# A change to a kernel

A Trainium2 kernel in raw Bass. Each change is traced through the code before it is run; then its result is given, and at the end why.

## The inputs

From the reference program:

~~~python
kernel_name = 'mk_decoder_preln_d2_seqx_r4_7cd703'
~~~

The reference program's inputs, by name, type and shape:

~~~text
x: float32 [16, 100, 256]
ctx_1024: float32 [16, 361, 256]
mask_BxSxS2_bk1: bool [16, 100, 361]
L0_attn_w_in: float32 [128, 256]
L0_attn_w_out: float32 [256, 128]
L0_attn_w_gate: float32 [256, 256]
L0_attn_b_gate: float32 [256]
L0_attn_log_decay: float32 [64]
L0_attn_frequency: float32 [64]
L0_attn_coupling: float32 [4, 16, 16]
L0_attn_w_mlp1: float32 [1024, 256]
L0_attn_b_mlp1: float32 [1024]
L0_attn_w_mlp2: float32 [256, 1024]
L0_attn_b_mlp2: float32 [256]
L0_attn_ln1_g: float32 [256]
L0_attn_ln1_b: float32 [256]
L0_attn_ln2_g: float32 [256]
L0_attn_ln2_b: float32 [256]
L0_xattn_Wq: float32 [256, 256]
L0_xattn_bq: float32 [256]
L0_xattn_Wk: float32 [256, 256]
L0_xattn_bk: float32 [256]
L0_xattn_Wv: float32 [256, 256]
L0_xattn_bv: float32 [256]
L0_xattn_Wo: float32 [256, 256]
L0_xattn_bo: float32 [256]
L0_ffn_group_centroids: float32 [8, 256]
L0_ffn_expert_centroids: float32 [32, 256]
L0_ffn_bias: float32 [32]
L0_ffn_wg: float32 [32, 256, 512]
L0_ffn_wu: float32 [32, 256, 512]
L0_ffn_wd: float32 [32, 512, 256]
L0_ffn_sg: float32 [256, 512]
L0_ffn_su: float32 [256, 512]
L0_ffn_sd: float32 [512, 256]
L1_attn_Wq: float32 [256, 256]
L1_attn_bq: float32 [256]
L1_attn_Wk: float32 [256, 256]
L1_attn_bk: float32 [256]
L1_attn_Wv: float32 [256, 256]
L1_attn_bv: float32 [256]
L1_attn_Wo: float32 [256, 256]
L1_attn_bo: float32 [256]
L1_xattn_Wq: float32 [256, 256]
L1_xattn_bq: float32 [256]
L1_xattn_Wk: float32 [256, 256]
L1_xattn_bk: float32 [256]
L1_xattn_Wv: float32 [256, 256]
L1_xattn_bv: float32 [256]
L1_xattn_Wo: float32 [256, 256]
L1_xattn_bo: float32 [256]
L1_ffn_gate_w: float32 [8, 256]
L1_ffn_gate_b: float32 [8]
L1_ffn_expert_bias: float32 [8]
L1_ffn_w1: float32 [8, 256, 1024]
L1_ffn_b1: float32 [8, 1024]
L1_ffn_w2: float32 [8, 1024, 256]
L1_ffn_b2: float32 [8, 256]
~~~

## The kernel

This version passes the check below. Parts that the changes do not touch are left out, as marked.

~~~python
from contextlib import contextmanager
import numpy as np
import concourse.bass as bass
from concourse import mybir
from concourse.alu_op_type import AluOpType as ALU
F32 = mybir.dt.float32
BF16 = mybir.dt.bfloat16
I32 = mybir.dt.int32
U32 = mybir.dt.uint32
U8 = mybir.dt.uint8
ACT = mybir.ActivationFunctionType
AX = mybir.AxisListType
P = 128
B, T, D = 16, 100, 256
G = 4
NG = B // G
GT = G * T
S2 = 361
H, DH = 16, 16
# ... lines 20 to 66 left out
BWIDTHS = [("ident_b", P), ("tile_diag", G * T), ("head_sel", H), ("before", T), ("ones_b", T)]
# ... lines 68 to 94 left out
def host_layout(inp):
# ... lines 96 to 99 left out
    def row(v):
        return np.broadcast_to(v[None, :], (P, v.shape[0]))
# ... lines 102 to 107 left out
    w_in_t = inp["L0_attn_w_in"].T
    bd = np.zeros((P, P), np.float32)
    for part in range(2):
        for h in range(4):
            at = part * NSTATE + 16 * h
            bd[at:at + 16, at:at + 16] = inp["L0_attn_coupling"][h]
    t = np.arange(T)
    keep = np.ones(T, np.float32)
    keep[[CHUNK - 1, T - 1]] = 0.0
    cos, sin = rope_tables()
    a = {
        "ident": np.eye(P, dtype=np.float32),
        "chunk_keep": np.tile(row(keep), (1, G)),
        "tidx": row(np.arange(CHUNK, dtype=np.float32)),
        "rot_sign": np.repeat(np.array([-1.0, 1.0], np.float32), NSTATE)[:, None],
        "freq": np.tile(inp["L0_attn_frequency"], 2)[:, None],
        "log_decay": np.tile(inp["L0_attn_log_decay"], 2)[:, None],
        "w_in": k_major(w_in_t), "w_in_swap": k_major(w_in_t[:, swap]),
        "w_gate": k_major(inp["L0_attn_w_gate"].T), "w_out": inp["L0_attn_w_out"].T,
        "coupling": bd, "coupling_swap": bd[:, swap],
        "ln1_g": col(inp["L0_attn_ln1_g"]), "ln1_b": col(inp["L0_attn_ln1_b"]),
        "ln2_g": col(inp["L0_attn_ln2_g"]), "ln2_b": col(inp["L0_attn_ln2_b"]),
        "b_gate_row": row(inp["L0_attn_b_gate"]),
        "w_mlp1": k_major(inp["L0_attn_w_mlp1"].T), "b_mlp1": col(inp["L0_attn_b_mlp1"]),
        "w_mlp2": k_major(inp["L0_attn_w_mlp2"].T), "b_mlp2_row": row(inp["L0_attn_b_mlp2"]),
        "rope_cos": cos, "rope_sin": sin,
        "centroids": rows_to(np.concatenate([inp["L0_ffn_expert_centroids"],
                                             inp["L0_ffn_group_centroids"]]), D),
        "f0_bias_row": row(inp["L0_ffn_bias"]),
        "f0_sg": k_major(inp["L0_ffn_sg"]), "f0_su": k_major(inp["L0_ffn_su"]),
        "f0_sd": k_major(inp["L0_ffn_sd"]), "iota_e": row(np.arange(E0, dtype=np.float32)),
        "f1_gate_w": k_major(inp["L1_ffn_gate_w"].T), "f1_gate_b_row": row(inp["L1_ffn_gate_b"]),
        "f1_ebias_row": row(inp["L1_ffn_expert_bias"]),
# ... lines 141 to 147 left out
    for x, name in (("x0", "L0_xattn"), ("x1", "L1_xattn")):
        for m in "qkvo":
            w, b = inp[f"{name}_W{m}"].T, inp[f"{name}_b{m}"]
# ... lines 151 to 155 left out
    for m in "qkvo":
        w, b = inp[f"L1_attn_W{m}"], inp[f"L1_attn_b{m}"]
# ... lines 158 to 167 left out
    bf = mybir.dt.np(BF16)
    big = np.zeros((P, G, T), np.float32)
    big[t, :, t] = 1.0
    head_sel = np.zeros((P, H), np.float32)
    for part in range(2):
        head_sel[SHIFT_ROW + part * H + np.arange(H), np.arange(H)] = 1.0
    before = np.zeros((P, T), np.float32)
    before[:T] = (t[:, None] < t[None, :])
    c = {"ident_b": np.eye(P), "tile_diag": big.reshape(P, -1), "head_sel": head_sel,
         "before": before, "ones_b": np.ones((P, T))}
    consts = np.concatenate([np.asarray(c[n], np.float32) for n, _ in BWIDTHS], axis=1).astype(bf)
    ctx = inp["ctx_1024"]
    return {
# ... lines 181 to 186 stand in the diff
        "wu": inp["L0_ffn_wu"].reshape(E0, KD, P, HID).transpose(0, 2, 1, 3),
        "wd": inp["L0_ffn_wd"].reshape(E0, HID // P, P, D).transpose(0, 2, 1, 3),
        "w1": inp["L1_ffn_w1"].reshape(E1, KD, P, FF).transpose(0, 2, 1, 3),
        "b1": inp["L1_ffn_b1"].reshape(E1, FF // P, P).transpose(0, 2, 1),
        "w2": inp["L1_ffn_w2"].reshape(E1, FF // P, P, D).transpose(0, 2, 1, 3),
        "b2": inp["L1_ffn_b2"],
    }
class Program:
    def __init__(self, nc, ins, out):
        self.nc = nc
        self.ins = ins
        self.out = out
# ... lines 199 to 202 left out
        self.k_stack = [dram("k_stack_0", [B, 6, P, 2, S2], BF16), dram("k_stack_1", [2, 6, P, B, T], BF16),
                        dram("k_stack_2", [B, 6, P, 2, S2], BF16)]
# ... lines 205 to 245 left out
    def sbuf(name, shape, dt=F32):
        cm = nc.sbuf_tensor(f"{label}_{name}", shape, dt)
        cms.append(cm)
        return cm.__enter__()
# ... lines 250 to 258 left out
def stage_setup(prog):
    nc = prog.nc
    with stage(nc, "setup") as (sem, sbuf, psum):
# ... lines 262 to 275 left out
        with nc.Block() as block:
# ... lines 277 to 283 left out
            def _(v):
# ... lines 285 to 304 left out
                for table, by_pos in ((prog.rot_cos, halfa), (prog.rot_sin, sn)):
                    view = table[:].rearrange("p (g t) -> p g t", g=G)
                    for at in (0, CHUNK):
                        width = min(CHUNK, T - at)
                        step(nc.vector.tensor_copy(
                            view[:, :, at:at + width],
                            by_pos[:, 0:width].unsqueeze(1).broadcast_to([P, G, width])))
# ... lines 312 to 352 left out
def stage_mixer(prog):
# ... lines 354 to 359 left out
    with stage(nc, "mixer") as (sem, sbuf, psum):
        x_in = sem("x_in")
# ... lines 362 to 373 left out
        g_base = sem("g_base")
# ... lines 375 to 402 left out
        ctx = [sbuf(f"ctx{s}", [P, KD, S2]) for s in range(2)]
        full = [sbuf(f"full{l}", [P, KD, S2]) for l in range(2)]
        rest = [sbuf(f"rest{l}", [P, KD, S2]) for l in range(2)]
        part = [sbuf(f"part{s}", [P, 3, KD, S2], BF16) for s in range(4)]
# ... lines 407 to 416 left out
        def run(engine, front, step):
            front(1)
            step(1, 2)
            with engine.Fori(2, NG) as i:
                step(i, i + 1)
            step(NG, None)
        def group(dram, n):
            return dram[bass.ds((n - 1) * G, G)].rearrange("g t d -> t g d")
        with nc.Block() as block:
            @block.sync
            def _(sp):
                def front(n):
                    earlier(sp, x_free, n)
                    sp.dma_start(xg[:], group(x_dram, n)).then_inc(x_in, 16)
# ... lines 431 to 452 left out
            def _(ve):
# ... lines 454 to 462 left out
                def moments(k, src, n):
# ... lines 464 to 467 left out
                    ve.sem_inc(v_apart, 1)
# ... lines 469 to 479 left out
                def front(n, between=None):
                    earlier(ve, pe_x2t, n)
                    ve.wait_ge(x_in, n * 16)
# ... lines 483 to 491 left out
                def step(n, n_next):
# ... lines 493 to 552 left out
                    ve.wait_ge(g_base, n)
# ... lines 554 to 561 left out
            def _(g):
# ... lines 563 to 569 left out
                def next_ctx(n, n_next, j):
                    if n_next is not None or j + 2 < G:
                        wait_unit(g, pe_key, n, 2 * j + 1)
                        g.sem_inc(g_apart, 1)
# ... lines 574 to 580 left out
                def step(n, n_next):
# ... lines 582 to 588 left out
                    nc.gpsimd.tensor_tensor(base[:], base[:],
                                            prog.w("b_mlp2_row")[0:T].unsqueeze(1).broadcast_to([T, G, D]),
                                            ALU.add).then_inc(g_base, 1)
# ... lines 592 to 650 left out
            def _(pe):
# ... lines 652 to 716 left out
                run(pe, lambda n: None, step)
def stage_queries(prog, layer):
# ... lines 719 to 725 left out
    NK = len(KINDS)
    STORED = KD * len(Q_PARTS) * 16
    with stage(nc, f"queries{layer}") as (sem, sbuf, psum):
        x_in, v_stat, g_rstd, v_norm = sem("x_in"), sem("v_stat"), sem("g_rstd"), sem("v_norm")
# ... lines 730 to 757 left out
        def run(engine, front, step):
            front(1)
            step(1, 2)
            with engine.Fori(2, NG) as i:
                step(i, i + 1)
            step(NG, None)
        def group(dram, n):
            return dram[bass.ds((n - 1) * G, G)].rearrange("g t d -> t g d")
        with nc.Block() as block:
            @block.sync
            def _(sp):
                def step(n, n_next):
                    if with_keys:
                        sp.wait_ge(a_xt, n)
                        sp.wait_ge(v_xt, n)
                        for k in range(KD):
                            sp.dma_start(prog.xn_t[bass.ds((n - 1) * G, G), :, k].rearrange("g p t -> p g t"),
                                         xt[:, k, :].rearrange("p (g t) -> p g t", g=G)).then_inc(xt_stored, 16)
                    for c, (_, stack, parts) in enumerate(KINDS):
                        sp.wait_ge(v_part3[c], n)
                        for m in range(KD):
                            for k, at, end, by in parts:
                                places = stack[m, at:end:by, :, bass.ds((n - 1) * G, G)].rearrange("g p b t -> p g (b t)")
                                sp.dma_start(places, part[c][:, k, m].unsqueeze(1).broadcast_to(places.shape)
                                             ).then_inc(stored[c], 16)
                with sp.Fori(1, NG + 1) as i:
                    sp.dma_start(xg[:, bass.ds((i - 1) * G, G), :], group(x_dram, i)).then_inc(x_in, 16)
                    sp.wait_ge(x_in, i * 16)
                    sp.sem_inc(landed, 1)
                run(sp, lambda n: None, step)
# ... lines 788 to 792 left out
            def _(ve):
                def x_of(n, j):
                    return xg[:, bass.ds(n * G + (j - G), 1), :].rearrange("t b d -> t (b d)")
                def moments(n):
                    ve.wait_ge(x_in, n * 16)
                    ve.sem_inc(v_apart, 1)
# ... lines 799 to 802 left out
                    ve.sem_inc(v_apart, 1)
# ... lines 804 to 819 left out
                def biased(n, c):
# ... lines 821 to 823 left out
                    for m in range(KD):
# ... lines 825 to 828 left out
                        for rot, (dst, table) in enumerate(((full[c], "rope_cos"), (turned[c], "rope_sin"))):
                            bias = prog.w(f"{name}_b{kind}" + ("_rot" if rot else ""))[:, m:m + 1]
                            ins = nc.vector.scalar_tensor_tensor(
                                dst[:, m, :].rearrange("p (g t) -> p g t", g=G),
                                banks_of(c, rot, m).rearrange("p (g t) -> p g t", g=G), bias,
                                prog.w(table).unsqueeze(1).broadcast_to([P, G, T]), ALU.add, ALU.mult)
# ... lines 835 to 869 left out
                run(ve, front, step)
# ... lines 871 to 878 left out
            def _(act):
# ... lines 880 to 894 left out
                run(act, turn, step)
            @block.tensor
            def _(pe):
# ... lines 898 to 920 left out
                run(pe, turn, step)
def stage_attention(prog, layer):
    nc = prog.nc
    name = ("x0", "s", "x1")[layer]
    masked = layer == 2
    NK = (S2, T, S2)[layer]
    x_dram, out_dram = prog.x[(1, 3, 4)[layer]], prog.x[(2, 4, 5)[layer]]
    v_src = prog.xn_t if layer == 1 else prog.ins["ctx_t"]
    NKT = -(-NK // P)
    KEYS = [(k * P, min(P, NK - k * P)) for k in range(NKT)]
    WIDE_Q, WIDE_K = (T, NK) if layer == 1 else (P, P)
    Q_SPAN = -(-((H // 2 - 1) * T + WIDE_Q) // 32) * 32
    K_SPAN = -(-((H // 2 - 1) * NK + NKT * WIDE_K) // 32) * 32
    M_SPAN = NKT * P
    HB = min(512 // NK, 4)
    NU = H // (2 * HB)
    NQ = H // G
    NPU = NQ * NKT
    HH = H // 2
    at_unit = {-(-(u + 1) * (NPU - (NKT > 1)) // NU) - 1: u for u in range(NU)}
# ... lines 941 to 946 stand in the diff
    with stage(nc, f"attn{layer}") as (sem, sbuf, psum):
# ... lines 948 to 955 stand in the diff
        a_shift = [pair(f"a_shift{h}_") for h in range(2)]
        pe_val, v_val = pair("pe_val"), pair("v_val")
        pe_prob, a_prob = pair("pe_prob"), pair("a_prob")
        pe_av = pair("pe_av")
        a_acc = pair("a_acc")
        pe_rows, v_rows, pe_turn, v_turn, pe_out, v_out = (
            pair(n) for n in ("pe_rows", "v_rows", "pe_turn", "v_turn", "pe_out", "v_out"))
        v_link = [pair(f"v_link{k}_") for k in range(6)]
        stored, out_free = pair("stored"), pair("out_free")
        consts_set = sem("consts_set")
        heads_set = sem("heads_set")
        g_order = sem("g_order")
        v_apart = sem("v_apart")
        q_sb = [sbuf(f"q{s}", [P, 2, Q_SPAN], BF16) for s in range(2)]
        k_sb = [sbuf(f"k{s}", [P, 2, K_SPAN], BF16) for s in range(2)]
        src = [sbuf(f"src{s}", [P, KD, NK]) for s in range(2)]
        xin = [sbuf(f"xin{s}", [T, D]) for s in range(2)]
        base = [sbuf(f"base{s}", [T, D]) for s in range(2)]
        xo = [sbuf(f"xo{s}", [T, D]) for s in range(2)]
        val = [sbuf(f"val{s}", [P, NKT, H, 2 * DH]) for s in range(2)]
        prob = sbuf("prob", [P, 2, NKT, GT])
        nmax = [sbuf(f"nmax{s}", [T, H]) for s in range(2)]
        split = [[sbuf(f"split{h}_{s}", [T, 2, H], BF16) for s in range(2)] for h in range(2)]
        acc = sbuf("acc", [P, GT])
        rden = sbuf("rden", [T, H])
        rows = sbuf("rows", [T, H, DH])
        turned = sbuf("turned", [P, KD, T])
# ... lines 983 to 988 stand in the diff
        ps_acc = psum("ps_acc", [P, 512])
        ps_misc = psum("ps_misc", [P, 512])
        ident, ident_b = prog.w("ident"), prog.c("ident_b")
        def by_head(tile, h, n):
            return tile[:, h, 0:HH * n].rearrange("p (h n) -> p h n", h=HH)
        def seq(s, n):
            return n * 2 + (s - 2)
        def run(engine, head, step, tail):
            head(0, 1, None)
            step(0, 1, None, 1)
            with engine.Fori(1, 7) as i:
                step(1, i, i, i + 1)
                step(0, i + 1, i, i + 1)
            step(1, 7, 7, 8)
            step(0, 8, 7, 8)
            step(1, 8, 8, None)
            tail(1, 8)
        with nc.Block() as block:
            @block.sync
            def _(sp):
                def load_half(s, n, h):
                    b = seq(s, n)
                    for dst, n_cols, stack, of_context in ((q_sb[s], T, prog.q_stack[layer], False),
                                                           (k_sb[s], NK, prog.k_stack[layer], layer != 1)):
                        rows_of = (stack[bass.ds(b, 1), :, :, h].rearrange("b g (d h) n -> (b g d) h n", h=HH)
                                   if of_context else
                                   stack[h, :, :, bass.ds(b, 1)].rearrange("g (d h) b t -> (g d) h (b t)", h=HH))
                        sp.dma_start(by_head(dst, h, n_cols)[0:SHIFT_ROW], rows_of).then_inc(half_in[h][s], 16)
                def load_src(s, n):
                    sp.dma_start(src[s][:], v_src[bass.ds(seq(s, n), 1)].rearrange("b p k n -> p (b k) n")
                                 ).then_inc(src_in[s], 16)
                def load_x(s, n):
                    sp.dma_start(xin[s][:], x_dram[bass.ds(seq(s, n), 1)].rearrange("b t d -> t (b d)")
                                 ).then_inc(x_in[s], 16)
# ... lines 1023 to 1028 stand in the diff
                                 ).then_inc(stored[s], 16)
                    sp.wait_ge(stored[s], n * 16)
                    sp.sem_inc(out_free[s], 1)
                def step(s, n, n_prev, n_next, more=True):
                    if more:
                        if masked:
                            sp.wait_ge(g_mask[s], n)
                            load_mask(s, n + 1)
                        sp.wait_ge(pe_val[s], n * NKT)
# ... lines 1038 to 1043 stand in the diff
                        store(1 - s, n_prev)
                    if more:
                        sp.wait_ge(pe_prob[s], n * NPU)
                        load_half(s, n + 1, 1)
                for s in range(2):
                    sp.sem_inc(out_free[s], 1)
# ... lines 1050 to 1055 stand in the diff
                step(0, 1, None, 1)
                with sp.Fori(1, 7) as i:
                    step(1, i, i, i + 1)
                    step(0, i + 1, i, i + 1)
                step(1, 7, 7, 8)
                step(0, 8, 7, 8, more=False)
                step(1, 8, 8, None, more=False)
                store(1, 8)
            @block.tensor
            def _(pe):
                def score_unit(s, n, u, n_cur):
                    if u == 0 or u == NU // 2:
                        pe.wait_ge(half_in[2 * u // NU][s], n * 32)
                    if u >= 2:
                        pe.wait_ge(v_max[s], n * NU - NU + u - 1)
                    elif n_cur is not None:
                        pe.wait_ge(v_val[1 - s], n_cur)
                    for j in range(2):
                        for hh in range(HB):
                            h = (u * 2 + j) * HB + hh
                            out = ps_score[0:WIDE_Q, (u % 2) * 2 + j, hh * NK:(hh + 1) * NK]
                            at_q, at_k = h % HH * T, h % HH * NK
                            ins = nc.tensor.matmul(out, q_sb[s][0:SHIFT_ROW, h // HH, at_q:at_q + WIDE_Q],
                                                   k_sb[s][0:SHIFT_ROW, h // HH, at_k:at_k + NK],
                                                   start=True, stop=True)
                    ins.then_inc(pe_score[s], 1)
                def values(s, n):
                    pe.wait_ge(src_in[s], n * 16)
                    for t, (at, rows_) in enumerate(KEYS):
                        if t % 2 == 0:
                            pe.wait_ge(v_max[s], n * NU - (1 if len(KEYS) > 2 and t < 2 else 0))
# ... lines 1087 to 1093 left out
                                        split[h][s][:].rearrange("t a h -> t (a h)"), ident_b[0:T, 0:T]
                                        ).then_inc(pe_shift[h][s], 1)
                def prob_unit(s, n, k, n_prev):
                    q4, t = k // NKT, k % NKT
                    at = KEYS[t][0]
                    if k == 0 and masked:
                        pe.wait_ge(g_mask[s], n)
                    if k % (NPU // 2) == 0:
                        if isinstance(n, int):
                            pe.wait_ge(heads_set, 4)
                        pe.wait_ge(a_shift[2 * k // NPU][s], n)
                    if k >= 2:
                        pe.wait_ge(a_prob[s], n * NPU - NPU + k - 1)
# ... lines 1107 to 1113 stand in the diff
                        h = q4 * G + j
# ... lines 1115 to 1122 stand in the diff
                        pe.wait_ge(v_val[s], n)
# ... lines 1124 to 1130 stand in the diff
                                                   prob[0:rows_, q4 % 2, t, j * T:(j + 1) * T],
                                                   start=(t == 0), stop=(t == NKT - 1))
                    ins.then_inc(pe_av[s], 1)
                def to_rows(s, n):
                    pe.wait_ge(a_acc[s], n)
                    for q4 in range(NQ):
                        ins = nc.tensor.transpose(ps_misc[0:T, q4 * P:(q4 + 1) * P], acc[:, q4 * T:(q4 + 1) * T], ident)
                    ins.then_inc(pe_rows[s], 1)
                def turn(s, n):
                    pe.wait_ge(v_rows[s], n)
                    for k in range(KD):
                        ins = nc.tensor.transpose(ps_misc[:, k * T:(k + 1) * T],
                                                  rows[:].rearrange("t h d -> t (h d)")[:, k * P:(k + 1) * P],
# ... lines 1144 to 1151 left out
                def head(s, n, n_cur):
# ... lines 1153 to 1156 left out
                def step(s, n, n_prev, n_next):
                    for k in range(NPU):
                        prob_unit(s, n, k, n_prev)
                        if k == LAST_AV and n_prev is not None:
                            weigh_values(1 - s, n_prev, NQ - 1, None)
                        if k in av_at:
                            weigh_values(s, n, av_at[k], n_prev)
                        if k == SHIFT_B:
                            pe.wait_ge(a_shift[0][s], n)
                            shift_rows(s, n, 1)
                        if n_prev is not None:
                            if k == ROWS:
                                pe.wait_ge(a_shift[1][s], n)
                                to_rows(1 - s, n_prev)
                            if k == TURN:
                                turn(1 - s, n_prev)
                            if k == OUT:
                                project(1 - s, n_prev)
                        if n_next is not None:
                            if k in at_unit:
                                score_unit(1 - s, n_next, at_unit[k], n)
                            if k == SHIFT_A:
                                if n_prev is not None:
                                    pe.wait_ge(v_out[1 - s], n_prev)
# ... lines 1181 to 1185 left out
                def tail(s, n):
                    weigh_values(s, n, NQ - 1, None)
                    pe.wait_ge(v_out[1 - s], n)
                    to_rows(s, n)
                    turn(s, n)
                    project(s, n)
                pe.wait_ge(consts_set, 1)
                run(pe, head, step, tail)
            @block.scalar
            def _(act):
                def shift_rows(s, n, h):
                    act.wait_ge(pe_shift[h][s], n)
                    nc.scalar.copy(by_head(q_sb[s], h, T)[SHIFT_ROW:P],
                                   ps_misc[:].bitcast(BF16)[SHIFT_ROW:P, 0:T].unsqueeze(1).broadcast_to([32, HH, T])
                                   ).then_inc(a_shift[h][s], 1)
                def head(s, n, _):
                    shift_rows(s, n, 0)
                def step(s, n, n_prev, n_next):
                    for k in range(NPU):
                        q4, t = k // NKT, k % NKT
                        rows_ = KEYS[t][1]
                        act.wait_ge(pe_prob[s], n * NPU - NPU + k + 1)
                        if t == 0:
                            if q4 >= 2:
                                act.wait_ge(pe_av[s], n * NQ - NQ + q4 - 1)
                            elif n_prev is not None:
                                act.wait_ge(pe_av[1 - s], n_prev * NQ + q4 - 1)
                        nc.scalar.activation(prob[0:rows_, q4 % 2, t, :], ps_prob[k % 2][0:rows_, 0:GT], ACT.Exp,
                                             scale=DH ** -0.5).then_inc(a_prob[s], 1)
                        if k == LAST_AV and n_prev is not None:
                            tail(1 - s, n_prev)
                        if k == SHIFT_B:
                            shift_rows(s, n, 1)
                        if k == SHIFT_A and n_next is not None:
                            shift_rows(1 - s, n_next, 0)
                def tail(s, n):
                    act.wait_ge(pe_av[s], n * NQ)
                    nc.scalar.copy(acc[:], ps_acc[:, 0:GT]).then_inc(a_acc[s], 1)
                for s in range(2):
                    for h in range(2):
                        nc.scalar.copy(by_head(k_sb[s], h, NK)[SHIFT_ROW:P],
                                       prog.c("head_sel")[SHIFT_ROW:P, h * HH:(h + 1) * HH].unsqueeze(2)
                                       .broadcast_to([32, HH, NK])).then_inc(heads_set, 1)
                run(act, head, step, tail)
            @block.vector
            def _(ve):
                def score_unit(s, n, u):
                    ve.wait_ge(pe_score[s], n * NU - NU + u + 1)
                    if masked:
                        if u == 0:
                            ve.wait_ge(g_mask[s], n)
                        ve.sem_inc(v_apart, 1)
                        for j in range(2):
                            h = u * 2 + j
                            ins = nc.vector.tensor_tensor_reduce(
                                masked_score[:, h % HH, :], ps_score[0:T, (u % 2) * 2 + j, 0:NK], mask[s][:, 0:NK], -1.0, -FLOOR,
# ... lines 1242 to 1251 left out
                def split_shift(s, n, h):
                    here = nmax[s][:, h * HH:(h + 1) * HH]
                    ve.wait_ge(v_max[s], n * NU - NU + (h + 1) * NU // 2)
                    nc.vector.tensor_copy(split[h][s][:, 0, h * HH:(h + 1) * HH], here).then_inc(v_link[2 + h][s], 1)
                    ve.wait_ge(v_link[2 + h][s], n)
                    nc.vector.tensor_tensor(split[h][s][:, 1, h * HH:(h + 1) * HH], here,
                                            split[h][s][:, 0, h * HH:(h + 1) * HH], ALU.subtract
                                            ).then_inc(v_split[h][s], 1)
                def values(s, n):
                    for t, (_, rows_) in enumerate(KEYS):
                        ve.wait_ge(pe_val[s], n * NKT - (NKT - 1 - t))
# ... lines 1263 to 1266 left out
                def to_rows(s, n):
# ... lines 1268 to 1271 left out
                    nc.vector.tensor_tensor(rows[:], heads[:, :, 0:DH], rden[:].unsqueeze(2).broadcast_to([T, H, DH]),
# ... lines 1273 to 1277 left out
                def project(s, n):
                    ve.wait_ge(g_base[s], n)
# ... lines 1280 to 1282 left out
                def head(s, n, _):
# ... lines 1284 to 1286 left out
                def step(s, n, n_prev, n_next):
                    for k in range(NPU):
                        if n_prev is not None:
                            if k == ROWS:
                                to_rows(1 - s, n_prev)
                            if k == TURN:
                                turn(1 - s, n_prev)
                            if k == OUT:
                                project(1 - s, n_prev)
# ... lines 1296 to 1300 left out
                def tail(s, n):
                    to_rows(s, n)
                    turn(s, n)
                    project(s, n)
                for s in range(2):
                    nc.vector.memset(val[s][:, :, :, DH:DH + 1], 1.0)
                    nc.vector.memset(val[s][:, :, :, DH + 1:], 0.0)
                    if layer != 1:
                        nc.vector.memset(q_sb[s][0:SHIFT_ROW, :, HH * T:], 0.0)
                        nc.vector.memset(k_sb[s][:, :, HH * NK:], 0.0)
                    if masked:
# ... lines 1312 to 1316 left out
                run(ve, head, step, tail)
            @block.gpsimd
            def _(g):
                def set_base(s, n, before):
                    if before is not None:
                        g.wait_ge(*before)
                    if not (isinstance(n, int) and n == 1):
                        g.wait_ge(v_out[s], n - 1)
                    g.wait_ge(x_in[s], n * 16)
                    nc.gpsimd.tensor_tensor(base[s][:], xin[s][:], prog.w(f"{name}_bo_row")[0:T], ALU.add
                                            ).then_inc(g_base[s], 1)
                def set_mask(s, n, n_prev, before):
                    if before is not None:
                        g.wait_ge(*before)
                    if n_prev is not None:
                        g.wait_ge(pe_prob[s], n_prev * NPU)
# ... lines 1333 to 1348 stand in the diff
    NKT = len(KEYS)
    HH = H // 2
    NU = HH
    NQ = H // G
    NPU = NQ * NKT
    NC_ = E0 + NGRP
    Q_WIDE = -(-((HH - 1) * T + P) // 32) * 32
    K_WIDE = -(-((HH - 1) * S2 + NKT * P) // 32) * 32
    SCORE_AT = {1: 0, 2: 1, 4: 2, 5: 3, 6: 4, 8: 5, 9: 6, 10: 7}
    AV_AT = {4: 0, 7: 1, 10: 2}
    LAST_AV, SHIFT_B, ROWS, TURN, OUT, SHIFT_A = 1, 2, 3, 5, 7, 9
    STATS, NORMAL, LOGITS, SOFTEN = 8, 11, 1, 8
    ROUTE_AT = (0, 2, 4, 6, 8, 10, 12, 14, 16, 20, 23, 25, 27, 29, 31, 33)
    HOT_PART, POS_PART = 8, 10
    def route_part(b, k):
        for m in range(NG - 1):
            at = (b - (G * m + G + 1)) * NPU + k - LOGITS - 1
# ... lines 1366 to 1370 left out
    with stage(nc, "cross0") as (sem, sbuf, psum):
        def pair(label):
            return [sem(f"{label}{s}") for s in range(2)]
        half_in = [pair(f"half_in{h}_") for h in range(2)]
        src_in, x_in = pair("src_in"), pair("x_in")
        g_base, pe_score, v_max = sem("g_base"), sem("pe_score"), sem("v_max")
        v_coarse, v_split, pe_shift, a_shift = (pair(n) for n in ("v_coarse", "v_split", "pe_shift", "a_shift"))
        pe_val, a_val, pe_prob, a_prob, pe_av, a_acc = (
            sem(n) for n in ("pe_val", "a_val", "pe_prob", "a_prob", "pe_av", "a_acc"))
# ... lines 1380 to 1387 left out
        rows_stored = pair("rows_stored")
# ... lines 1389 to 1395 left out
        w_in = [pair(f"w_in{k}_") for k in range(3)]
        rows_in, pe_turned, v_turned = pair("rows_in"), pair("pe_turned"), pair("v_turned")
        pe_pre = [pair(f"pe_pre{m}_") for m in range(NUP)]
        a_act = [pair(f"a_act{m}_") for m in range(NUP)]
        v_gated = [pair(f"v_gated{m}_") for m in range(NUP)]
        pe_sum, a_out, added = pair("pe_sum"), pair("a_out"), sem("added")
        q_sb = [sbuf(f"q{s}", [P, 2, Q_WIDE], BF16) for s in range(2)]
        k_sb = [sbuf(f"k{s}", [P, 2, K_WIDE], BF16) for s in range(2)]
        src = [sbuf(f"src{s}", [P, KD, S2]) for s in range(2)]
        xin = [sbuf(f"xin{s}", [T, D]) for s in range(2)]
        base = [sbuf(f"base{s}", [T, D]) for s in range(2)]
        val = [sbuf(f"val{s}", [P, NKT, H, 2 * DH]) for s in range(2)]
        prob = sbuf("prob", [P, 2, NKT, GT])
# ... lines 1409 to 1443 left out
        keep = sbuf("keep", [T, G, TOPK])
# ... lines 1445 to 1461 left out
        query_flat = [q_sb[s][:].rearrange("p h n -> p (h n)") for s in range(2)]
        val_flat = [val[s][:].rearrange("p k h d -> p (k h d)") for s in range(2)]
        prob_flat = prob[:].rearrange("p a k n -> p (a k n)")
# ... lines 1465 to 1478 left out
        def by_head(tile, h, n):
            return tile[:, h, 0:HH * n].rearrange("p (h n) -> p h n", h=HH)
# ... lines 1481 to 1485 left out
        with nc.Block() as block:
            @block.sync
            def _(sp):
                def load_half(b, h):
                    s = b % 2
                    sp.dma_start(by_head(q_sb[s], h, T)[0:SHIFT_ROW],
                                 prog.q_stack[0][h, :, :, b:b + 1].rearrange("g (d h) b t -> (g d) h (b t)", h=HH)
                                 ).then_inc(half_in[h][s], 16)
                    sp.dma_start(by_head(k_sb[s], h, S2)[0:SHIFT_ROW],
                                 prog.k_stack[0][b:b + 1, :, :, h].rearrange("b g (d h) n -> (b g d) h n", h=HH)
                                 ).then_inc(half_in[h][s], 16)
                def load_src(b):
                    sp.dma_start(src[b % 2][:], prog.ins["ctx_t"][b]).then_inc(src_in[b % 2], 16)
                def load_x(b):
                    sp.dma_start(xin[b % 2][:], prog.x[1][b]).then_inc(x_in[b % 2], 16)
# ... lines 1501 to 1517 left out
                for b in range(B):
                    if b + 2 < B:
                        sp.wait_ge(pe_val, NKT * (b + 1))
                        load_src(b + 2)
                        sp.wait_ge(g_base, b + 1)
                        load_x(b + 2)
                        sp.wait_ge(pe_prob, NPU * b + NPU // 2)
# ... lines 1525 to 1527 left out
                    if b + 2 < B:
                        sp.wait_ge(pe_prob, NPU * (b + 1))
# ... lines 1530 to 1535 left out
                sp.wait_ge(pe_prob, NPU * (B - 1))
                load_up(0)
                sp.wait_ge(pe_av, NQ * (B - 1))
                load_down(0)
                store_rows(B - 1)
                sp.wait_ge(pe_av, NQ * B)
# ... lines 1542 to 1558 left out
            def _(pe):
                def score_unit(b, u):
# ... lines 1561 to 1565 left out
                    elif b > 0:
                        pe.wait_ge(a_val, NKT * b)
                    for j in range(2):
                        h = 2 * u + j
                        at_q, at_k = h % HH * T, h % HH * S2
                        ins = nc.tensor.matmul(ps_score[:, (u % 2) * 2 + j, 0:S2],
                                               q_sb[s][0:SHIFT_ROW, h2, at_q:at_q + P],
                                               k_sb[s][0:SHIFT_ROW, h2, at_k:at_k + S2], start=True, stop=True)
                    ins.then_inc(pe_score, 1)
                def values(b):
                    s = b % 2
                    pe.wait_ge(src_in[s], 16 * (b // 2 + 1))
# ... lines 1578 to 1591 left out
                def prob_unit(b, k):
                    s, q4, t = b % 2, k // NKT, k % NKT
                    at, done = KEYS[t][0], b * NPU + k
                    if k % (NPU // 2) == 0:
                        pe.wait_ge(a_shift[2 * k // NPU], b + 1)
                    if done >= 2:
                        pe.wait_ge(a_prob, done - 1)
                    for j in range(G):
                        h = q4 * G + j
                        at_q, at_k = h % HH * T, h % HH * S2 + at
# ... lines 1602 to 1605 left out
                def weigh_values(b, q4):
                    if q4 == 0:
                        pe.wait_ge(a_val, NKT * (b + 1))
                        if b > 0:
                            pe.wait_ge(a_acc, b)
                    for t, (_, rows_) in enumerate(KEYS):
                        pe.wait_ge(a_prob, b * NPU + q4 * NKT + t + 1)
# ... lines 1613 to 1653 left out
                        nc.tensor.matmul(out, prog.c("before")[0:T, :], any_hot[:, j, :], start=True, stop=False)
# ... lines 1655 to 1808 left out
            def _(act):
                def exp(b, k):
                    q4, t = k // NKT, k % NKT
                    rows_ = KEYS[t][1]
                    act.wait_ge(pe_prob, b * NPU + k + 1)
                    if t == 0 and b * NQ + q4 >= 2:
                        act.wait_ge(pe_av, b * NQ + q4 - 1)
                    nc.scalar.activation(prob[0:rows_, q4 % 2, t, :], ps_prob[k % 2][0:rows_, 0:GT], ACT.Exp,
                                         scale=DH ** -0.5).then_inc(a_prob, 1)
                def keep_acc(b):
                    act.wait_ge(pe_av, NQ * (b + 1))
                    nc.scalar.copy(acc[:], ps_acc[:, 0:GT]).then_inc(a_acc, 1)
                def values(b):
                    for t, (_, rows_) in enumerate(KEYS):
                        act.wait_ge(pe_val, NKT * b + t + 1)
# ... lines 1824 to 1847 left out
                for s in range(2):
                    for h in range(2):
                        nc.scalar.copy(by_head(k_sb[s], h, S2)[SHIFT_ROW:P],
                                       prog.c("head_sel")[SHIFT_ROW:P, h * HH:(h + 1) * HH].unsqueeze(2)
                                       .broadcast_to([32, HH, S2])).then_inc(heads_set, 1)
# ... lines 1853 to 1907 left out
            def _(ve):
# ... lines 1909 to 1921 left out
                def split_shift(b, h):
                    here, into = nmax[b % 2][:, h * HH:(h + 1) * HH], split[h][b % 2]
                    ve.wait_ge(v_max, b * NU + (h + 1) * NU // 2)
                    nc.vector.tensor_copy(into[:, 0, h * HH:(h + 1) * HH], here).then_inc(v_coarse[h], 1)
# ... lines 1926 to 1935 left out
                def project(b):
                    ve.wait_ge(g_base, b + 1)
# ... lines 1938 to 1964 left out
                def route(m, part, bank):
# ... lines 1966 to 2006 left out
                    elif part == 6:
# ... lines 2008 to 2013 left out
                        nc.vector.tensor_tensor(gap[:], etop[:, :, 0:TOPK],
                                                etop[:, :, 0:1].broadcast_to([T, G, TOPK]), ALU.subtract).then_inc(v_gap, 1)
# ... lines 2016 to 2032 left out
                    elif part == POS_PART:
                        ve.wait_ge(pe_pos, m + 1)
                        nc.vector.tensor_tensor(
                            prod[:], hot[:],
                            bank[0:T, POS_COLS:POS_COLS + G * E0].rearrange("p (g e) -> p g e", g=G).unsqueeze(2)
                            .broadcast_to([T, G, TOPK, E0]), ALU.mult).then_inc(v_pos, 1)
# ... lines 2039 to 2078 left out
                def shared_out(m):
                    ve.wait_ge(pe_down, m + 1)
                    for h in range(2):
                        here = prog.x2[:, m * G + 2 * h:m * G + 2 * h + 2, :]
# ... lines 2083 to 2187 left out
            def _(g):
                def set_base(b):
                    if b >= 2:
                        g.wait_ge(v_out, b - 1)
                    g.wait_ge(x_in[b % 2], 16 * (b // 2 + 1))
                    nc.gpsimd.tensor_tensor(base[b % 2][:], xin[b % 2][:], bias_sum[:], ALU.add).then_inc(g_base, 1)
                    g.wait_ge(g_base, b + 1)
# ... lines 2195 to 2264 left out
def stage_route1(prog):
    nc = prog.nc
    x_dram = prog.x[5]
    with stage(nc, "route1") as (sem, sbuf, psum):
        x_in, v_stat, g_rstd, v_norm = sem("x_in"), sem("v_stat"), sem("g_rstd"), sem("v_norm")
# ... lines 2270 to 2305 left out
        def run(engine, front, step):
            front(1)
            step(1, 2)
            with engine.Fori(2, NG) as i:
                step(i, i + 1)
            step(NG, None)
        with nc.Block() as block:
            @block.sync
            def _(sp):
                with sp.Fori(1, NG + 1) as i:
                    sp.dma_start(xg[:, bass.ds((i - 1) * G, G), :],
                                 x_dram[bass.ds((i - 1) * G, G)].rearrange("g t d -> t g d")).then_inc(x_in, 16)
                    sp.wait_ge(x_in, i * 16)
                    sp.sem_inc(landed, 1)
# ... lines 2320 to 2339 left out
            def _(act):
                def front(n):
                    act.wait_ge(v_norm, n)
                    nc.scalar.copy(kept[:, bass.ds((n - 1) * G, G), :], xf[:]).then_inc(a_keep, 1)
# ... lines 2344 to 2371 left out
            def _(ve):
# ... lines 2373 to 2375 left out
                def moments(n):
                    ve.wait_ge(x_in, n * 16)
                    ve.sem_inc(v_apart, 1)
# ... lines 2379 to 2382 left out
                    ve.sem_inc(v_apart, 1)
# ... lines 2384 to 2398 left out
                def step(n, n_next):
                    used = [0]
                    def link(ins, apart=False):
# ... lines 2402 to 2404 left out
                        if apart:
                            ve.sem_inc(v_apart, 1)
# ... lines 2407 to 2419 left out
                    if n_next is not None:
# ... lines 2421 to 2424 left out
                        ve.sem_inc(v_apart, 1)
# ... lines 2426 to 2431 left out
                    nc.vector.tensor_tensor(
                        hot[:, bass.ds((n - 1) * G, G), :],
                        prog.w("iota_e")[0:T, 0:E1].unsqueeze(1).broadcast_to([T, G, E1]),
                        argf[:, :, 0:1].broadcast_to([T, G, E1]), ALU.is_equal).then_inc(v_hot, 1)
# ... lines 2436 to 2469 left out
def stage_experts1(prog):
# ... lines 2471 to 2474 left out
    with stage(nc, "experts1") as (sem, sbuf, psum):
        def pair(label):
            return [sem(f"{label}{s}") for s in range(2)]
# ... lines 2478 to 2496 left out
        def run(engine, body):
            body(1, False)
            with engine.Fori(2, ROUNDS) as i:
                body(i, False)
            body(ROUNDS, True)
        with nc.Block() as block:
# ... lines 2503 to 2522 left out
            def _(g):
                def body(n, last):
                    for s in range(2):
                        earlier(g, pe_xt[s], n)
                        g.dma_start(xe[s][:], prog.expert_in.rearrange("(c p) d -> c p d", p=P)
                                    [bass.ds(n * 2 + (s - 2), 1)].rearrange("c p d -> p (c d)")).then_inc(rows_in[s], 16)
# ... lines 2529 to 2606 left out
def stage_combine1(prog):
    nc = prog.nc
    with stage(nc, "combine1") as (sem, sbuf, psum):
        x_in, got_in = ([sem(f"{n}{k}") for k in range(NG)] for n in ("x_in", "got_in"))
# ... lines 2611 to 2613 left out
        with nc.Block() as block:
            @block.sync
            def _(sp):
                for k in range(NG):
                    here = slice(k * G, (k + 1) * G)
                    sp.dma_start(acc[:, here], prog.x[5][here].rearrange("g t d -> t g d")).then_inc(x_in[k], 16)
                for k in range(NG):
                    here = slice(k * G, (k + 1) * G)
                    sp.wait_ge(v_out, k + 1)
                    sp.dma_start(prog.out[here].rearrange("g t d -> t g d"), acc[:, here]).then_inc(stored, 16)
                sp.wait_ge(stored, NG * 16)
            @block.gpsimd
            def _(g):
                for b in range(B):
                    g.indirect_dma_start(got[:, b, :], None, prog.expert_out,
                                         bass.IndirectOffsetOnAxis(prog.row1[:, b:b + 1], 0)).then_inc(got_in[b // G], 16)
            @block.vector
            def _(ve):
                for k in range(NG):
                    here = slice(k * G, (k + 1) * G)
                    ve.wait_ge(x_in[k], 16)
                    ve.wait_ge(got_in[k], 16 * G)
                    nc.vector.tensor_tensor(acc[:, here], got[:, here], acc[:, here], ALU.add).then_inc(v_out, 1)
def build(nc, ins, out):
    prog = Program(nc, ins, out)
# ... lines 2639 to 2655 left out
    ins = {name[3:]: nc.dram_tensor(name, a.shape, mybir.dt.from_np(a.dtype), kind="ExternalInput").ap()
           for name, a in arrays.items()}
# ... lines 2658 to 2661 left out
~~~

## The check

Each version is built for the chip and then run in the instruction-level simulator with its race detector on. The run must end, and the outputs must be finite and agree with the reference within bounds. A version can fail by a data race, a semaphore race, a deadlock, NaN or inf, wrong values, a read of memory that it has not written, or a refusal by the build. The simulator fills memory that was never written with NaN and refuses most reads of bytes that still belong to an earlier tile. The race detector takes semaphore waits and drains, with what follows from them, as order. Queue order serves between TensorE's matmuls and transposes, except in the row-tile case below; on another engine it does not order a compute instruction's write after an earlier compute instruction's read, whatever the distance. It also counts as data races, when nothing orders them, two engines on one PSUM bank and 32-partition quadrant, reads included; two matmuls from different row tiles of one tiling mode into one bank and quadrant; and two Pool instructions in which different Q7 cores both read or both write the same 16 partitions, the cores being counted from each operand's start partition. A wait on an engine's compute instruction covers its earlier compute instructions. Most reads of SBUF or PSUM bytes last written under another tensor's name are refused, padding included.

## Change 1, to the kernel above

~~~diff
--- before.py
+++ after.py
@@ -181,6 +181,7 @@
         "x": inp["x"],
         "ctx_t": ctx.reshape(B, S2, KD, P).transpose(0, 3, 2, 1),
         "mask": inp["mask_BxSxS2_bk1"],
+        "mask_t": inp["mask_BxSxS2_bk1"][:, :, S2 // P * P:].transpose(0, 2, 1),
         "packed": packed,
         "consts": consts,
         "wg": inp["L0_ffn_wg"].reshape(E0, KD, P, HID).transpose(0, 2, 1, 3),
@@ -941,6 +942,9 @@
     if NKT > 1:
         LAST_AV, SHIFT_B, ROWS, TURN, OUT, SHIFT_A = 1, 2, 3, 5, 7, 9
         av_at = {3 * g + 4: g for g in range(NQ - 1)}
+        if masked:
+            LAST_AV, SHIFT_B, ROWS, TURN, OUT, SHIFT_A = 2, 3, 4, 6, 8, 10
+            av_at = {3 * g + 5: g for g in range(NQ - 1)}
     else:
         LAST_AV, SHIFT_B, ROWS, TURN, OUT, SHIFT_A = 0, 0, 1, 2, 3, 3
         av_at = {g + 1: g for g in range(NQ - 1)}
@@ -948,8 +952,9 @@
         def pair(label):
             return [sem(f"{label}{s}") for s in range(2)]
         half_in = [pair(f"half_in{h}_") for h in range(2)]
-        src_in, x_in, mask_in = pair("src_in"), pair("x_in"), pair("mask_in")
-        g_base, g_mask = pair("g_base"), pair("g_mask")
+        src_in, x_in, mask_in, keep_in = pair("src_in"), pair("x_in"), pair("mask_in"), pair("keep_in")
+        g_base, g_mask, g_keep, g_capped, g_kept = (
+            pair(n) for n in ("g_base", "g_mask", "g_keep", "g_capped", "g_kept"))
         pe_score, v_max = pair("pe_score"), pair("v_max")
         v_split = [pair(f"v_split{h}_") for h in range(2)]
         pe_shift = [pair(f"pe_shift{h}_") for h in range(2)]
@@ -983,6 +988,10 @@
         if masked:
             mask8 = [sbuf(f"mask8_{s}", [T, NK], U8) for s in range(2)]
             mask = [sbuf(f"mask{s}", [T, M_SPAN], BF16) for s in range(2)]
+            LAST = NKT - 1
+            TAIL = KEYS[LAST][1]
+            mask8_t = [sbuf(f"mask8_t{s}", [TAIL, T], U8) for s in range(2)]
+            keep = [sbuf(f"keep{s}", [TAIL, T]) for s in range(2)]
             masked_score = sbuf("masked_score", [T, HH, NK], BF16)
         ps_score = psum("ps_score", [P, 4, 512])
         ps_prob = [psum(f"ps_prob{k}", [P, 512]) for k in range(2)]
@@ -1023,6 +1032,9 @@
                 def load_mask(s, n):
                     sp.dma_start(mask8[s][:], prog.ins["mask"][bass.ds(seq(s, n), 1)].rearrange("b t n -> t (b n)")
                                  ).then_inc(mask_in[s], 16)
+                def load_keep(s, n):
+                    sp.dma_start(mask8_t[s][:], prog.ins["mask_t"][bass.ds(seq(s, n), 1)].rearrange("b n t -> n (b t)")
+                                 ).then_inc(keep_in[s], 16)
                 def store(s, n):
                     sp.wait_ge(v_out[s], n)
                     sp.dma_start(out_dram[bass.ds(seq(s, n), 1)].rearrange("b t d -> t (b d)"), xo[s][:]
@@ -1038,6 +1050,8 @@
                         load_src(s, n + 1)
                         sp.wait_ge(g_base[s], n)
                         load_x(s, n + 1)
+                        if masked:
+                            load_keep(s, n + 1)
                         sp.wait_ge(pe_prob[s], n * NPU - NPU // 2)
                         load_half(s, n + 1, 0)
                     if n_prev is not None:
@@ -1050,6 +1064,7 @@
                     load_half(s, 1, 0)
                     if masked:
                         load_mask(s, 1)
+                        load_keep(s, 1)
                     load_half(s, 1, 1)
                     load_src(s, 1)
                     load_x(s, 1)
@@ -1107,7 +1122,8 @@
                     elif n_prev is not None:
                         pe.wait_ge(a_prob[1 - s], n_prev * NPU + k - 1)
                     out = ps_prob[k % 2]
-                    if masked:
+                    by_matmul = masked and t < LAST
+                    if by_matmul:
                         nc.tensor.matmul(out[:, 0:GT], mask[s][:, at:at + P], prog.c("tile_diag")[0:T, :],
                                          start=True, stop=False)
                     for j in range(G):
@@ -1115,8 +1131,8 @@
                         at_q, at_k = h % HH * T, h % HH * NK + at
                         ins = nc.tensor.matmul(out[0:WIDE_K, j * T:(j + 1) * T],
                                                k_sb[s][:, h // HH, at_k:at_k + WIDE_K],
-                                               q_sb[s][:, h // HH, at_q:at_q + T], start=not masked,
-                                               stop=not masked or j == G - 1)
+                                               q_sb[s][:, h // HH, at_q:at_q + T], start=not by_matmul,
+                                               stop=not by_matmul or j == G - 1)
                     ins.then_inc(pe_prob[s], 1)
                 def weigh_values(s, n, q4, n_prev):
                     if q4 == 0:
@@ -1124,7 +1140,10 @@
                         if n_prev is not None:
                             pe.wait_ge(a_acc[1 - s], n_prev)
                     for t, (_, rows_) in enumerate(KEYS):
-                        pe.wait_ge(a_prob[s], n * NPU + (q4 * NKT + t + 1 - NPU))
+                        if masked and t == LAST:
+                            pe.wait_ge(g_kept[s], n * NQ + (q4 + 1 - NQ))
+                        else:
+                            pe.wait_ge(a_prob[s], n * NPU + (q4 * NKT + t + 1 - NPU))
                         for j in range(G):
                             ins = nc.tensor.matmul(ps_acc[32 * j:32 * j + 32, q4 * T:(q4 + 1) * T],
                                                    val[s][0:rows_, t, q4 * G + j, :],
@@ -1333,16 +1352,52 @@
                     g.wait_ge(mask_in[s], n * 16)
                     g.sem_inc(g_order, 1)
                     nc.gpsimd.tensor_scalar(mask[s][:, 0:NK], mask8[s][:], BIG, None, ALU.mult).then_inc(g_mask[s], 1)
+                def set_keep(s, n, before):
+                    g.wait_ge(*before)
+                    g.wait_ge(keep_in[s], n * 16)
+                    g.sem_inc(g_order, 1)
+                    nc.gpsimd.tensor_scalar(keep[s][:], mask8_t[s][:], -1.0, 1.0, ALU.mult, ALU.add).then_inc(g_keep[s], 1)
+                def keep_probs(s, n, q4, before):
+                    g.wait_ge(*before)
+                    g.wait_ge(a_prob[s], n * NPU + (q4 * NKT + NKT - NPU))
+                    here = prob[0:TAIL, q4 % 2, LAST, :].rearrange("p (h t) -> p h t", h=G)
+                    g.sem_inc(g_order, 1)
+                    nc.gpsimd.tensor_scalar(here, here, 2.0, None, ALU.min).then_inc(g_capped[s], 1)
+                    g.wait_ge(g_capped[s], n * NQ + (q4 + 1 - NQ))
+                    nc.gpsimd.tensor_tensor(here, here, keep[s][:].unsqueeze(1).broadcast_to([TAIL, G, T]),
+                                            ALU.mult).then_inc(g_kept[s], 1)
                 def head(s, n, _):
                     if masked:
                         set_mask(s, n, None, None)
-                    set_base(s, n, (g_mask[s], n) if masked else None)
+                        set_keep(s, n, (g_mask[s], n))
+                    set_base(s, n, (g_keep[s], n) if masked else None)
                 def step(s, n, n_prev, n_next):
                     if n_next is not None:
                         if masked:
                             set_mask(1 - s, n_next, n_prev, (g_base[s], n))
-                        set_base(1 - s, n_next, (g_mask[1 - s], n_next) if masked else (g_base[s], n))
-                run(g, head, step, lambda *a: None)
+                            if n_prev is not None:
+                                keep_probs(1 - s, n_prev, NQ - 1, (g_mask[1 - s], n_next))
+                            set_keep(1 - s, n_next, (g_kept[1 - s], n_prev * NQ) if n_prev is not None
+                                     else (g_mask[1 - s], n_next))
+                        else:
+                            set_base(1 - s, n_next, (g_base[s], n))
+                    elif masked:
+                        keep_probs(1 - s, n_prev, NQ - 1, (g_base[s], n))
+                    if masked:
+                        for q4 in range(NQ - 1):
+                            if q4 > 0:
+                                before = (g_kept[s], n * NQ + (q4 - NQ))
+                            elif n_next is not None:
+                                before = (g_keep[1 - s], n_next)
+                            else:
+                                before = (g_kept[1 - s], n_prev * NQ)
+                            keep_probs(s, n, q4, before)
+                        if n_next is not None:
+                            set_base(1 - s, n_next, (g_kept[s], n * NQ - 1))
+                def tail(s, n):
+                    if masked:
+                        keep_probs(s, n, NQ - 1, (g_kept[s], n * NQ - 1))
+                run(g, head, step, tail)
 def stage_cross_experts(prog):
     nc = prog.nc
     KEYS = [(at, min(P, S2 - at)) for at in range(0, S2, P)]
~~~

### Trace

**1. The hunks.**
- Host: adds `mask_t` = mask[:, :, 256:] transposed, [16,105,100].
- Masked schedule: LAST_AV..SHIFT_A = 2,3,4,6,8,10; `av_at` = {5:0, 8:1, 11:2}.
- Semaphores: `keep_in`, `g_keep`, `g_capped`, `g_kept` pairs.
- SBUF: `mask8_t` [105,100] U8 ×2, `keep` [105,100] F32 ×2.
- sync: `load_keep` after `load_x`, and in the prologue.
- PE: `prob_unit` drops the mask matmul for t = 2; `weigh_values` waits `g_kept` for t = 2.
- Pool: `set_keep`, `keep_probs`, new order with `set_base` last, and a real `tail`.

**2. Constants for layer 2.** NK=361, NKT=3, KEYS=(0,128),(128,128),(256,105), LAST=2, TAIL=105. NQ=4, NPU=12, HB=1, NU=8. `at_unit` keys are 1,2,4,5,6,8,9,10. Layer 1 has masked False, so `masked and ...` short-circuits before LAST, and its Pool step still calls `set_base(1-s, n_next, (g_base[s], n))`. Unchanged there.

**3. PSUM flags without the mask matmul.** For t=2 each of four matmuls has start=True, stop=True into columns j*100..j*100+99 of `ps_prob[k % 2]`. Each start clears the bank's written bits but not its data, as the Trainium skill's PSUM page states, and none accumulates afterwards. Exp reads rows 0:105, columns 0:400, all written. The last read of k_sb is 7*361+256+128 = 2911, within K_SPAN = 2912, whose tail is memset. Closed.

**4. Does the arithmetic still mask?** Tail scores now lack BIG. `tensor_tensor_reduce` uses -1.0 and -FLOOR, which reads as a negated maximum with a floor; that fits BIG negative and mask 1 = hidden. The definition of BIG is not printed. keep = 1 - mask8, so hidden keys get 0. The maximum comes from masked scores, so a kept probability is near or below 1 and the cap 2.0 leaves it alone. A hidden key may exceed 1, is capped, then multiplied by 0. Exp overflow needs a scaled excess above 88: implausible for ordinary rows; for a fully hidden row it depends on the unprinted FLOOR. The denominator comes from the ones column of `val`, thus after masking. Consistent.

**5. Pool counts, first trips.** Head: set_mask(0,1) → g_mask 1; set_keep(0,1) → g_keep 1; set_base after it. step(0,1,None,1): set_mask(1,1) waits g_base[0]≥1; set_keep(1,1) waits g_mask[1]≥1; keep_probs(0,1,0) waits g_keep[1]≥1 and a_prob ≥ 12+(2-11)=3, i.e. exps 0..2. It caps, waits g_capped ≥ 4+1-4 = 1, multiplies, g_kept = 1. q4=1 waits g_kept≥1 and a_prob≥6; q4=2 waits 2 and 9. set_base(1,1) waits g_kept[0]≥3. Matches.

**6. Middle trip, step(1,4,4,5).** set_mask(0,5) waits g_base[1]≥4 and pe_prob[0]≥48. keep_probs(0,4,3) waits g_mask[0]≥5 and a_prob[0]≥48, giving g_kept[0]=16. set_keep(0,5) waits g_kept[0]≥16, so the last reader of `keep[0]` is complete. keep_probs(1,4,0..2) leaves g_kept[1]=15; set_base(0,5) waits 4*4-1=15. Then step(0,5,4,5): set_mask(1,5) waits g_base[0]≥5. Correct.

**7. Last trips.** step(1,8,8,None): keep_probs(0,8,3) waits g_base[1]≥8, set in step(0,8,7,8); q4=0 waits g_kept[0]≥32. tail(1,8): waits g_kept[1]≥31 and a_prob≥96, giving 32. PE's tail waits g_kept[1] ≥ 32. No missing increment.

**8. Slots of `prob`.** Can Exp overwrite a slot while Pool or PE uses it? q4=2 waits pe_av for q4=0, and that PE group waited g_kept for q4=0, which covers both Pool instructions. Exp k=0 of the next sequence waits pe_av[1-s] ≥ 4*n_prev-1, k=3 waits 4*n_prev. Every reuse passes through PE's wait on Pool. PE waits a_prob for t=0,1 and g_kept for t=2. Ordered.

**9. `mask8_t` reuse and `keep_in`.** load_keep(s, n+1) follows `sp.wait_ge(g_base[s], n)`. set_base(s,n) is later on Pool than set_keep(s,n), with g_keep waited between by keep_probs(…,0) (in the head directly). So the read is done, and the wait for keep_in ≥ 16n has already passed before the next DMA increments it. One DMA per semaphore in flight. Loads reach n=8: step(1,7) and step(0,7). No semaphore race.

**10. Deadlock, PE against Pool.** At k=2 PE waits g_kept[1-s] ≥ 4*n_prev. Pool needs pe_prob[1-s] ≥ 12*n_prev (issued), exp 11 of the previous step (no dependence on k=2), and g_base[s] ≥ n. That set_base needs v_out[s] ≥ n-1 from OUT of the previous step, and g_kept for q4=2, needing exp 8. At k=5, weigh 0 needs exp 2; at k=8, weigh 1 needs exp 5; at k=11, weigh 2 needs exp 8. Exp 6 needs pe_av of q4=0 (PE k=5), exp 9 that of q4=1 (PE k=8); prob_unit 11 wants exps through 9. Exp 3 waits for weigh 3, at PE k=2 after prob_unit 2, and prob_unit 3 needs only exps through 1. No cycle.

**11. The shifted schedule around `ps_misc`.** k=3: PE waits a_shift[0], writes shift 1. k=4: waits a_shift[1], then to_rows waits a_acc. ACT runs tail after exp 2 and shift after exp 3, so both arrive. turn at 6 waits v_rows, project at 8, SHIFT_A at 10 waits v_out. ROWS, TURN and OUT now coincide with score units 2, 4, 5; on PE the row work precedes the unit, and the printed VE loop also puts it first. ACT's exp 10 and shift at 10 need pe_shift issued at PE k=10; PE k=11 needs a_prob for exp 9 only. VE lines 1296 to 1300 are not printed.

**12. Sync.** Step (s,n) waits g_base[s] ≥ n before load_half. set_base(s,n) finishes around k=8 of the preceding PE step, while load_half(s,n+1) is wanted only in the next one. The later set_base adds no circular need.

**13. Legality.** Pool touches only SBUF. `here` is F32, partitions 0:105, as is `keep`; all start at partition 0, so Q7 cores keep their own 16 partitions. The in-place cap and the multiply are separated by g_capped, which the GPSIMD page's warning on consecutive Pool instructions demands across cores. U8 input with F32 output is a conversion like set_mask's. The DMA is [105,100] on both sides, contiguous rows. Growth is about 1 KiB per partition; semaphores in this stage total roughly 82. Lines 2639 to 2655, which prepare arrays, are left out; `mask_t` has the dtype of `mask`.

**14. Weighing.** No fault follows from the printed lines. The riskiest access is Pool's in-place write of `prob[0:105, q4 % 2, 2]` between Exp and PE, closed by `pe.wait_ge(g_kept[s], n * NQ + (q4 + 1 - NQ))` with Exp's pe_av wait. Residual risk lies in the unprinted VE schedule, array preparation and FLOOR. The forecast is a pass.

Verdict before the run: it passes the check (chance of passing: 84 in 100).

### Result

The version passed the check. It also gave the right result on a Trainium2 chip.

## Why change 1 passed

A near version deadlocked:

~~~text
DeadlockException: Deadlock detected!
simulate(): machine quiescent with 21 timeline(s) still parked — deadlock:
  Core 0: PE waits for PL, PL waits for DVE, DVE waits for PE.
  The program has branches, so an instruction said to be still to come may never run.
  Core 0: PE is stuck at I-13127 (Matmult, kernel.py:1148): attn2_g_kept1 (Sem124) is 0 and must be >= 1. PL I-14774 (TensorTensor, kernel.py:1365) would add 1, but comes 5 instructions after I-14764, where PL is stuck; 11 more instructions would add to it.
[cut]
~~~

From that version to this one (the hunks that bear on the fault; 3 others are left out):

~~~diff
--- before.py
+++ after.py
@@ -1373,11 +1375,11 @@
                     if n_next is not None:
                         if masked:
-                            set_mask(1 - s, n_next, n_prev, (g_kept[1 - s], n_prev * NQ - 1) if n_prev is not None
-                                     else (g_base[s], n))
+                            set_mask(1 - s, n_next, n_prev, (g_base[s], n))
                             if n_prev is not None:
                                 keep_probs(1 - s, n_prev, NQ - 1, (g_mask[1 - s], n_next))
                             set_keep(1 - s, n_next, (g_kept[1 - s], n_prev * NQ) if n_prev is not None
                                      else (g_mask[1 - s], n_next))
-                        set_base(1 - s, n_next, (g_keep[1 - s], n_next) if masked else (g_base[s], n))
+                        else:
+                            set_base(1 - s, n_next, (g_base[s], n))
                     elif masked:
                         keep_probs(1 - s, n_prev, NQ - 1, (g_base[s], n))
@@ -1387,8 +1389,10 @@
                                 before = (g_kept[s], n * NQ + (q4 - NQ))
                             elif n_next is not None:
-                                before = (g_base[1 - s], n_next)
+                                before = (g_keep[1 - s], n_next)
                             else:
                                 before = (g_kept[1 - s], n_prev * NQ)
                             keep_probs(s, n, q4, before)
+                        if n_next is not None:
+                            set_base(1 - s, n_next, (g_kept[s], n * NQ - 1))
                 def tail(s, n):
                     if masked:
~~~

The fragile place is where Pool refills `base` within a step. `set_base(1 - s, n_next, ...)` waits for `v_out[s] >= n - 1` in its own terms. That is `project(1 - s, n_prev)`, which PE feeds only at k = OUT = 8 of the same step. PE first needs `g_kept[s]` for head group 0, at k = 5.

The near version put `set_base` ahead of the three `keep_probs(s, n, q4, before)`. In `step(1, 1, 1, 2)`, PE needs `g_kept[1] >= 4 + (0 + 1 - 4) = 1`. The message shows exactly that: `attn2_g_kept1` is 0 and must be >= 1, while PL waits for DVE and DVE for PE. The TensorTensor that would add 1 lies after the instruction where PL is stuck. The message does not name PL's wait; it is likely `v_out[0] >= 1` inside `set_base(0, 2, ...)`.

This version starts group 0 from `(g_keep[1 - s], n_next)` and calls `set_base(1 - s, n_next, (g_kept[s], n * NQ - 1))` after group 2. None of groups 0 to 2 now depends on this step's `v_out`. PE passes k = 5, 8 and 11, its OUT work is issued, and `base` is refilled before the next sequence's projection. The rule comes from the code's waits and in-order queues, and the message confirms the cycle.

The trace in hindsight. The forecast was right. Step 10 decides it: it places the needed `v_out` at OUT of the previous step and finds that the three groups need only exps 2, 5 and 8. Steps 5 and 6 give the Pool order that makes this true. Step 11 has a false phrase: "exp 10 and shift at 10 need pe_shift". Exp 10 waits for `pe_prob[s]` >= 12n - 1 only; the shift alone waits for `pe_shift`. Nothing else depended on it. The other counts recompute, including 82 semaphores and k_sb's end at 2911. Step 4 rested on the unprinted BIG and FLOOR, step 11 on left-out Vector lines, and step 13 on the left-out array preparation. The pass settles these doubts for the tested inputs.

To carry over. When a change makes one engine's queue feed another engine several times in a step, check that no instruction queued ahead of an early feed waits for work that the fed engine issues only after that feed.
